# A change to a kernel

A Trainium2 kernel in raw Bass. Each change is traced through the code before it is run; then its result is given, and at the end why.

## The inputs

From the reference program:

~~~python
kernel_name = 'mk_flamingo_gated_d2_seqx_r4_7173f2'
~~~

The reference program's inputs, by name, type and shape:

~~~text
x: float32 [16, 128, 256]
ctx_1024: float32 [16, 128, 256]
mask_Bx1xS2_bk0: bool [16, 1, 128]
g_xattn: float32 [2]
g_ffn: float32 [2]
L0_ffn_Wg: float32 [256, 8]
L0_ffn_W_in: float32 [8, 256, 1024]
L0_ffn_W_out: float32 [8, 512, 256]
L1_xattn_Wq: float32 [256, 256]
L1_xattn_bq: float32 [256]
L1_xattn_Wk: float32 [256, 256]
L1_xattn_bk: float32 [256]
L1_xattn_Wv: float32 [256, 256]
L1_xattn_bv: float32 [256]
L1_ffn_gate_w: float32 [8, 256]
L1_ffn_w1: float32 [8, 256, 1024]
L1_ffn_w2: float32 [8, 1024, 256]
~~~

## The kernel

This version passes the check below. Parts that the changes do not touch are left out, as marked.

~~~python
import math
from contextlib import ExitStack
import numpy as np
import concourse.bass as bass
from concourse import mybir
ALU = mybir.AluOpType
ACT = mybir.ActivationFunctionType
AX = mybir.AxisListType
F32 = mybir.dt.float32
F32R = mybir.dt.float32r
BF16 = mybir.dt.bfloat16
F16 = mybir.dt.float16
# ... lines 13 to 15 left out
P = 128
NB, S, D = 16, 128, 256
T = NB * S
DC = D // P
E, K = 8, 2
QB = 4
NQ = NB // QB
# ... lines 23 to 26 left out
CAP = math.ceil(K * T / E * 1.25)
CT = CAP // P
# ... lines 29 to 33 left out
NA = max(TILES0, 2 * PAIRS1)
# ... lines 35 to 39 left out
PIECES = 4
# ... lines 41 to 58 left out
MAP_BLOCKS = 2
# ... lines 60 to 79 left out
def build(nc, x, ctxt, mask, g_xattn, g_ffn, wg0, w_in, w_out, wq, bq, wk, bk, wvT, wv, bvc, bv, wg1T, w1, w2, cf_d, out):
    with ExitStack() as ctx:
        def sb(name, shape, dt=F32):
            return ctx.enter_context(nc.sbuf_tensor(name, shape, dt))
        def sem(name):
            return ctx.enter_context(nc.semaphore(name))
# ... lines 86 to 94 left out
        vv = sb("vv", [P, NB, D])
        xn = sb("xn", [P, 2, QB, D])
        xT = sb("xT", [P, DC, QN])
        h1 = flat(cT_all[:, :, :])[:, 0:GROUPS * 512]
# ... lines 99 to 103 left out
        hhi, hlo = (sb(n, [P, FB0 * CAP], F32R) for n in ("hhi", "hlo"))
        mask_at = flat(cx[:, 0:QB, :]).bitcast(BF16)
        qT = flat(cx[:, 2 * QB:3 * QB, :]).rearrange("p (c n) -> p c n", c=DC)
# ... lines 107 to 113 stand in the diff
        bqbk = sb("bqbk", [P, DC])
        q_bias = sb("q_bias", [P, DC])
# ... lines 116 to 122 stand in the diff
        tg = sb("tg", [P, 4])
        tg2 = sb("tg2", [P, 1])
        sums = sb("sums", [P, 2, QB])
# ... lines 126 to 163 left out
        def context_at(q):
            return cT_all[:, :, q * QN:(q + 1) * QN]
# ... lines 166 to 173 left out
        PA, PB, PC, PD = psum("PA"), psum("PB"), psum("PC"), psum("PD")
# ... lines 175 to 177 left out
        wvg_psum = PA[:, 0, 0:(DC + 1) * E]
        def c(name):
            return cf[:, CF[name][0]:CF[name][1]]
        ident, decay = c("ident"), c("decay")
        before, ones_b = (cb[:, a:b] for a, b in (CB["before"], CB["ones"]))
# ... lines 183 to 198 left out
        def yk(q, k):
            return ((ys[:, 0:QB, :], ys[:, QB:2 * QB, :]),
                    (xg[:, 2 * CT - QB:2 * CT, :], ring[:, 0:QB * D].rearrange("p (b d) -> p b d", b=QB)))[q % 2][k]
        cf_in, cb_ready, g_in, small_in, mask_in = (sem(n) for n in (
            "cf_in", "cb_ready", "g_in", "small_in", "mask_in"))
        x_in = [sem(f"x_in{q}") for q in range(NQ)]
        ctx_in = [sem(f"ctx_in{q}") for q in range(NQ)]
# ... lines 206 to 212 stand in the diff
        var_ready, sd_ready = sem("var_ready"), sem("sd_ready")
        mean_ready, square_ready = sem("mean_ready"), sem("square_ready")
        ln_ready, root2_ready = sem("ln_ready"), sem("root2_ready")
# ... lines 216 to 227 left out
        win_in, wout_in = [[sem(f"{n}{layer}") for layer in (0, 1)] for n in ("win_in", "wout_in")]
        win_hi, win_lo, wout_hi, wout_lo = [[sem(f"{n}{layer}") for layer in (0, 1)] for n in (
            "win_hi", "win_lo", "wout_hi", "wout_lo")]
        g0_in = [sem(f"g0_in{s}") for s in range(2 * CT)]
        s0_out = [sem(f"s0_out{s}") for s in range(2 * CT)]
        xt0_done, xt0_hi, xt0_lo, hid0_done, gelu_done, hid0_used, h0_hi, h0_lo = (sem(n) for n in (
            "xt0_done", "xt0_hi", "xt0_lo", "hid0_done", "gelu_done", "hid0_used", "h0_hi", "h0_lo"))
        y0_done, y0_evac, ys0_free = sem("y0_done"), sem("y0_evac"), sem("ys0_free")
# ... lines 236 to 252 left out
        EV1 = {at: k + 1 for k, at in enumerate((
            ("cT", 0), ("v", 0), ("xT", 0), ("s", 0), ("w", 0), ("xT", 1), ("xT", 2), ("xT", 3), ("wv", 0),
            ("cT", 1), ("v", 1), ("cT", 2), ("cT", 3), ("v", 2), ("v", 3)))}
# ... lines 256 to 262 stand in the diff
            return context_at(NQ - 1) if q % 2 else xT[:, :, :]
# ... lines 264 to 270 stand in the diff
                if 0 <= q < NQ:
                    EV2[n, q] = len(EV2) + 1
        VAR, COEF, XN = {}, {}, {}
# ... lines 274 to 292 left out
        def piece_in(w, n):
# ... lines 294 to 300 left out
        def y1_at(par, t):
            return (PC, PD)[par][:, t, :]
# ... lines 303 to 308 left out
        def _(sp):
            for q in range(NQ):
                sp.dma_start(xs[:, q * QB:(q + 1) * QB, :],
                             x[q * QB:(q + 1) * QB].rearrange("b p d -> p b d")).then_inc(x_in[q], 16)
                if q == 0:
                    sp.dma_start(cf[:, :], cf_d).then_inc(cf_in, 16)
                sp.dma_start(cx[:, q * QB:(q + 1) * QB, :],
                             ctxt[q * QB:(q + 1) * QB].rearrange("b p d -> p b d")).then_inc(ctx_in[q], 16)
                if q == 0:
# ... lines 318 to 324 stand in the diff
                    for n, w in enumerate((wg0, wg1T)):
                        sp.dma_start(wg[:, n, :, 0:E], w.rearrange("(c p) e -> p c e", p=P)).then_inc(small_in, 16)
            sp.dma_start(wv_rows, wv.rearrange("(c p) d -> p c d", p=P)).then_inc(wv_in, 16)
            sp.dma_start(mask8[:, :], mask.rearrange("b o s -> (b o s)").partition_broadcast(P)).then_inc(mask_in, 16)
            def load(layer, wanted, first):
                src, n = ((w_in_v, w_out_v), (w1_v, w2_v))[layer][1 - first], (DC, (FB0, FB1)[layer])[1 - first]
                dst = raw[:, 0:WIN] if first else raw[:, WIN:WIN + (WOUT0, WOUT1)[layer]]
                sp.dma_start(dst.rearrange("p (c f) -> p c f", c=n), src[wanted])\
                    .then_inc((win_in if first else wout_in)[layer], 16)
            load(0, 0, False)
            sp.wait_ge(zero_ready, 1)
            for n in range(K * NQ):
                sp.dma_start(tiles(y_rows, n * QN, QB), ys[:, 0:QB, :]).then_inc(zero_out, 16)
            for q in range(NQ):
                if q == NQ - 1:
                    sp.wait_ge(ret_done, NQ)
                    load(0, 0, True)
                sp.wait_ge(xn_ready, XN[1, q])
                sp.dma_start(tiles(xn_rows[0], q * QN, QB), xn[:, q % 2]).then_inc(xn_out0[q % 2], 16)
            sp.wait_ge(xt0_done, PAIRS)
            for e in range(1, E):
                for hi, lo, first in ((win_hi[0], win_lo[0], True), (wout_hi[0], wout_lo[0], False)):
                    sp.wait_ge(hi, 2 * e)
                    sp.wait_ge(lo, 2 * e)
                    load(0, e, first)
            def fetch(q):
                for k in range(K):
                    sp.dma_start(yk(q, k), tiles(y_rows, k * T + q * QN, QB)).then_inc(y_in[q], 16)
            for hi, lo, first in ((win_hi[0], win_lo[0], True), (wout_hi[0], wout_lo[0], False)):
                sp.wait_ge(hi, 2 * E)
                sp.wait_ge(lo, 2 * E)
                load(1, 0, first)
            for s in range(2 * CT):
                sp.wait_ge(s0_out[s], 16 * E // 2)
            for q in range(NQ):
                if q >= 2:
                    sp.wait_ge(yk_used, q - 1)
                fetch(q)
            for q in range(NQ):
                sp.wait_ge(pv_used, q + 1)
                sp.dma_start(tiles(out, q * QN, QB), xs[:, q * QB:(q + 1) * QB, :]).then_inc(base_out, 16)
                if q == NQ - 1:
                    sp.wait_ge(gate_rows_ready, 1)
                    sp.dma_start(tiles(xn_rows[1], 0, NB)[:, :, D:DG], gate_rows[:, :, :]).then_inc(gate_out, 16)
                sp.wait_ge(xn_ready, XN[3, q])
                sp.dma_start(tiles(xn_rows[1], q * QN, QB)[:, :, 0:D], xn[:, xn3(q)]).then_inc(xn_out1[xn3(q)], 16)
            sp.wait_ge(tab_ready, 1)
            with sp.Fori(0, PAIRS1) as j:
                changes = sp.value_load(tabi[0:1, TAB_LANDED, bass.ds(j, 1)], min_val=0, max_val=16 * (E + 1))
                with sp.If(changes > 0):
# ... lines 375 to 377 left out
                    for hi, lo, first in ((win_hi[1], win_lo[1], True), (wout_hi[1], wout_lo[1], False)):
                        sp.wait_ge(hi, need)
                        sp.wait_ge(lo, need)
                        load(1, e, first)
        @block.gpsimd
        def _(pool):
            pool.memset(ys[:, 0:QB, :], 0.0).then_inc(zero_ready, 1)
            for t in range(NQ):
# ... lines 386 to 390 left out
                if t == 0:
                    pool.wait_ge(cf_in, 16)
                    pool.wait_ge(small_in, 16 * 9)
                    pool.tensor_tensor(bqbk[:, :], bqk[:, 0, :], bqk[:, 1, :], ALU.mult).then_inc(wide_ready, 1)
                    for k in range(DC):
# ... lines 396 to 402 stand in the diff
            def gather0(e, behind=None):
                for t in range(CT):
                    s = (e % 2) * CT + t
                    if behind is not None:
                        pool.wait_ge(hid0_done, behind * STEPS0 + t + 2)
                    pool.indirect_dma_start(xg[:, s, :], None, xn_rows[0].ap(), bass.IndirectOffsetOnAxis(
                        ap=row_x[:, e % E * CT + t:e % E * CT + t + 1], axis=0)).then_inc(g0_in[s], 16)
                    if behind in (0, 1) and t < QB:
                        value_bias(behind * QB + t)
            def scatter0(e):
                for t in range(CT):
                    s = (e % 2) * CT + t
                    pool.wait_ge(y0_evac, 2 + e * CT + t + 1)
                    pool.indirect_dma_start(y_rows.ap(), bass.IndirectOffsetOnAxis(
                        ap=row_y[:, e * CT + t:e * CT + t + 1], axis=0), ys[:, s, :], None).then_inc(s0_out[s], 16)
                    if e >= 1:
                        pool.wait_ge(s0_out[s - CT if s >= CT else s + CT], 16 * ((e + 1) // 2))
                        pool.sem_inc(ys0_free, 1)
# ... lines 421 to 432 left out
            def share(q):
                pool.wait_ge(y_in[q], 32)
                n = q * QB + QB - 1
                rows = [yk(q, k)[:, QB - 1, :] for k in range(K)]
                for k in range(K):
                    ins = pool.tensor_tensor(rows[k], rows[k], gates[:, k * NB + n:k * NB + n + 1]
                                             .broadcast_to([P, D]), ALU.mult)
                for k in range(K):
                    ins.then_inc(pool_chain, 1)
                    pool.wait_ge(pool_chain, (q - 1) * K + k + 1)
# ... lines 443 to 449 stand in the diff
            early, last = slice(0, NB - QB), slice(NB - QB, NB)
            pool.wait_ge(chosen_ready, 1)
            pool.tensor_tensor(rr[:, 0, early], top[:, early, 1], top[:, early, 0], ALU.subtract)\
# ... lines 453 to 475 left out
            def gate1(p):
                for j in (2 * p, 2 * p + 1):
# ... lines 478 to 483 left out
                    pool.tensor_tensor(at, at, at_row[:, D:D + 1], ALU.add).then_inc(slot_gate_ready, 1)
# ... lines 485 to 519 left out
        def _(act):
# ... lines 521 to 533 left out
            def normalise(n, q, dst):
                act.wait_ge(coef_ready, COEF[n, q])
                for b in range(QB):
                    ins = act.activation(dst[:, b, :], xs[:, q * QB + b, :], ACT.Identity,
                                         scale=rstd[:, place(n, q), b:b + 1], bias=nmr[:, place(n, q), b:b + 1])
                ins.then_inc(xn_ready if n else xn0_ready, 1)
            def context_out(q):
                act.wait_ge(evac_ready, EV1["cT", q])
                act.activation(context_at(q), turned_at(q)[:, :, :], ACT.Copy).then_inc(evac_done, 1)
            def sums_out():
                act.wait_ge(evac_ready, EV1["s", 0])
                act.activation(flat(wg_mean[:, :, :]), wg_sum, ACT.Copy, scale=-1.0 / D).then_inc(evac_done, 1)
            def weights_out():
                act.wait_ge(evac_ready, EV1["w", 0])
                for k in range(DC):
                    act.activation(wqkT[:, k, :], PD[:, 1 - k, 0:D], ACT.Copy)
                    act.activation(q_bias[:, k:k + 1], q_bias_psum[k], ACT.Copy)
                    act.activation(wg[:, 1, k, E:E + 1], key_bias_psum[k], ACT.Copy, scale=SCALE)
                act.activation(row_term[:, :], row_term_psum, ACT.Copy, scale=SCALE).then_inc(evac_done, 1)
            def values_out(q):
                act.wait_ge(evac_ready, EV1["v", q])
                act.activation(flat(vv[:, q * QB:(q + 1) * QB, :]), flat(values_at(q)[:, :, :]), ACT.Copy)\
                    .then_inc(evac_done, 1)
            def rows_out(q):
                act.wait_ge(evac_ready, EV1["xT", q])
# ... lines 559 to 565 stand in the diff
                normalise(1, q, xn[:, q % 2])
            root(0, 0)
            normalise(0, 0, xn0[0])
            context_out(0)
# ... lines 570 to 592 left out
            def win0(e, k):
                act.wait_ge(win_in[0], e * 16 + 16)
                act.activation(whi[:, k * 2 * F0:(k + 1) * 2 * F0], raw[:, k * 2 * F0:(k + 1) * 2 * F0], ACT.Copy)\
                    .then_inc(win_hi[0], 1)
            def wout0(e, k):
                act.wait_ge(wout_in[0], e * 16 + 16)
                act.activation(whi[:, wout_half(k)], raw[:, wout_half(k)], ACT.Copy).then_inc(wout_hi[0], 1)
# ... lines 600 to 602 left out
            def hid0(e, first=False):
                for s in range(STEPS0 + 1):
# ... lines 605 to 611 left out
                    if s >= 1:
                        act.wait_ge(hid0_used, e * STEPS0 + s + 2)
                        act.activation(hid_at(hhi, s - 1), ga[:, (s - 1) % 4, :], ACT.Copy).then_inc(h0_hi, 1)
                    if s in (2, 4) and not first:
                        wout0(e, s // 2 - 1)
            def evac0(par, e, tiles_now):
                for t in tiles_now:
                    act.wait_ge(y0_done, e * CT + t + 1)
                    act.wait_ge(ys0_free, e * CT + t + 1)
                    act.activation(ys[:, par * CT + t, :], PD[:, (par * CT + t) % 2, 0:D], ACT.Copy)\
                        .then_inc(y0_evac, 1)
# ... lines 623 to 637 left out
            act.sem_inc(y0_evac, 2)
# ... lines 639 to 643 left out
            with act.Fori(0, E // 2 - 1) as i:
                for par in (1, 0):
                    e = i * 2 + 2 - par
# ... lines 647 to 661 stand in the diff
            def queries_out(q):
                act.wait_ge(evac2_ready, EV2["qT", q])
                for k in range(DC):
                    ins = act.activation(qT[:, k, :], PB[:, k, :], ACT.Identity, bias=q_bias[:, k:k + 1])
                ins.then_inc(evac2_done, 1)
            def exponents(q):
                act.wait_ge(sc_ready, q + 1)
                for b in range(QB):
                    ins = act.activation(prb[:, b, :], scores_at(q)[:, b * S:(b + 1) * S], ACT.Exp,
                                         bias=att[:, q % 2, 1, b:b + 1], scale=SCALE,
                                         accum_out=att[:, q % 2, 2, b:b + 1])
                ins.then_inc(exp_done, 1)
            def shares_turned(q):
                act.wait_ge(evac2_ready, EV2["pT", q])
                act.activation(pT[:, :, :], PA[:, 1, :].rearrange("p (b s) -> p b s", b=QB), ACT.Copy)\
                    .then_inc(evac2_done, 1)
            def last_norm(q):
# ... lines 679 to 684 stand in the diff
                rows_turned(t)
                if t >= 1:
                    exponents(t - 1)
# ... lines 688 to 702 left out
            def row_sums(q):
# ... lines 704 to 706 left out
                act.activation(mv[:, m, :, 0], sums[:, n - 1, :], ACT.Copy, scale=-1.0 / D).then_inc(mean_ready, 1)
                act.wait_ge(mean_ready, n)
                for b in range(QB):
                    ins = act.activation(junk[:, b, :], xs[:, q * QB + b, :], ACT.Square,
                                         bias=mv[:, m, b, 0:1], accum_out=mv[:, m, b, 1:2])
                ins.then_inc(square_ready, 1)
# ... lines 713 to 722 left out
            for b in range(QB):
                ins = act.activation(rr[:, 1, early + b:early + b + 1], rr[:, 0, early + b:early + b + 1], ACT.Exp,
# ... lines 725 to 805 left out
        def _(dve):
            links = [0]
            def link(ins):
                links[0] += 1
                ins.then_inc(chain, 1)
                dve.wait_ge(chain, links[0])
            def norm_stats(n, q):
                for b in range(QB):
                    ins = dve.bn_stats(stats[:, b, :], xs[:, q * QB + b, :])
                link(ins)
                for b in range(QB):
                    ins = dve.bn_aggr(mv[:, place(n, q), b, :], stats[:, b, :])
# ... lines 818 to 824 left out
            def best_two(src, tiles):
                for b in tiles:
                    ins = dve.max(top[:, b, :], src[:, b, :])
                link(ins)
                for b in tiles:
                    ins = dve.max_index(topi[:, b, :], top[:, b, :], src[:, b, :])
# ... lines 831 to 879 left out
            link(dve.tensor_copy(cb[:, :], cf[:, CF["before"][0]:CF["ones"][1]]))
# ... lines 881 to 891 left out
            def one_hots(layer):
# ... lines 893 to 898 left out
                dve.sem_inc(cum_ready, 1)
# ... lines 900 to 913 left out
            def turned_slots(layer):
# ... lines 915 to 917 left out
                dve.sem_inc(rows_ready, 1)
            slot, real = (PD[:, 0, 128 + n * NA:128 + (n + 1) * NA] for n in range(MAP_BLOCKS))
            def maps(layer, high_slot):
                dve.tensor_tensor(oha, high_slot.unsqueeze(2).broadcast_to([P, NG, NA]),
                                  c("iota_a").unsqueeze(1).broadcast_to([P, NG, NA]), ALU.is_equal)\
# ... lines 923 to 926 left out
                for n in range(MAP_PARTS):
                    at = slice(n * NG // MAP_PARTS, (n + 1) * NG // MAP_PARTS)
                    dve.tensor_tensor(ohb[:, at, :], smi[:, 1, at].unsqueeze(2).broadcast_to([P, NG // MAP_PARTS, P]),
                                      c("iota").unsqueeze(1).broadcast_to([P, NG // MAP_PARTS, P]), ALU.is_equal)\
                        .then_inc(map_ready, 1)
# ... lines 932 to 938 stand in the diff
            pick()
            link(dve.tensor_scalar(sm[:, 1, :], smi[:, 0, :], float(CAP), float(64), ALU.is_ge, ALU.mult))
            link(dve.scalar_tensor_tensor(sm[:, 2, :], eidx[:, :], float(CT), smi[:, 2, :], ALU.mult, ALU.add))
            link(dve.tensor_tensor(sm[:, 3, :], sm[:, 1, :], sm[:, 2, :], ALU.add))
            dve.wait_ge(zero_out, 16 * K * NQ)
            maps(0, sm[:, 3, :])
            link(dve.tensor_tensor(lg[:, :, :], lg[:, :, :], top[:, :, 0:1].broadcast_to([P, NB, E]), ALU.subtract))
            of_token = root_of(1)
            link(dve.tensor_tensor(lg[:, :, :], lg[:, :, :], of_token.unsqueeze(2).broadcast_to([P, NB, E]), ALU.mult))
            link(dve.tensor_tensor(rr[:, 0, :], top[:, :, 1], top[:, :, 0], ALU.subtract))
            link(dve.tensor_tensor(rr[:, 0, :], rr[:, 0, :], of_token, ALU.mult))
            dve.sem_inc(e_arg, 1)
            value_gates(0)
# ... lines 952 to 957 left out
            dve.sem_inc(target0_ready, 1)
            def gates0():
# ... lines 960 to 964 left out
                for k, p in enumerate((rr[:, 3, :], rr[:, 1, :])):
                    ins = dve.tensor_tensor(sm[:, 5, k * NB:(k + 1) * NB], p, sm[:, 4, k * NB:(k + 1) * NB], ALU.mult)
# ... lines 967 to 971 left out
                for k in range(K):
                    ins = dve.tensor_tensor(gates[:, k * NB:(k + 1) * NB], sm[:, 5, k * NB:(k + 1) * NB],
# ... lines 974 to 1017 left out
            dve.sem_inc(h0_lo, 4)
            dve.sem_inc(ys0_free, 2 * CT)
# ... lines 1020 to 1022 left out
            dve.sem_inc(hid0_used, 2)
# ... lines 1024 to 1036 left out
            def split1(before_it, hi_done, done, piece, now=range(PIECES)):
                for n in now:
                    dve.wait_ge(hi_done, before_it + n + 1)
                    low(piece(wlo, n), piece(raw, n), piece(whi, n)).then_inc(done, 1)
            def combine(q):
                dve.wait_ge(y_in[q], 32)
                for k in range(K):
                    for b in range(QB - 1 if q else QB):
                        n = q * QB + b
                        ins = dve.scalar_tensor_tensor(xs[:, n, :], yk(q, k)[:, b, :],
                                                       gates[:, k * NB + n:k * NB + n + 1], xs[:, n, :],
                                                       ALU.mult, ALU.add)
                    link(ins)
                if q:
# ... lines 1051 to 1062 stand in the diff
                quad = slice(q * QB, (q + 1) * QB)
                link(dve.tensor_tensor(lg[:, quad, :], logits[:, quad, 0:E],
                                       sd[:, place(2, q), :].unsqueeze(2).broadcast_to([P, QB, E]), ALU.mult))
                link(dve.tensor_tensor(part_lg[:, :, :], mixed[:, quad, :],
                                       att[:, q % 2, 3, :].unsqueeze(2).broadcast_to([P, QB, E]), ALU.mult))
                dve.sem_inc(lg_used, 1)
                link(dve.tensor_tensor(lg[:, quad, :], lg[:, quad, :], part_lg[:, :, :], ALU.add))
            def attended(q):
                dve.wait_ge(pv_done, q + 1)
                for b in range(QB):
                    xb = xs[:, q * QB + b, :]
                    n = q - NQ + 2
                    ins = dve.scalar_tensor_tensor(xb, PC[:, b // 2, (b % 2) * D:(b % 2 + 1) * D],
                                                   att[:, q % 2, 3, b:b + 1], xb, ALU.mult, ALU.add,
                                                   accum_out=sums[:, n, b:b + 1] if n >= 0 else None)
                link(ins)
                dve.sem_inc(pv_used, 1)
            def row_terms(q):
# ... lines 1081 to 1083 left out
                dve.sem_inc(row_read, 1)
            def highest(q):
# ... lines 1086 to 1088 left out
                link(dve.scalar_tensor_tensor(of[:, 5, :], of[:, 0, :], SCALE, of[:, 4, :], ALU.mult, ALU.add))
                link(dve.scalar_tensor_tensor(of[:, 1, :], of[:, 5, :], -1.0, of[:, 4, :], ALU.mult, ALU.add))
                dve.sem_inc(sc_ready, 1)
# ... lines 1092 to 1095 left out
            def chosen(q):
                best_two(lg, range(q * QB, (q + 1) * QB))
            def joined(q):
# ... lines 1099 to 1115 stand in the diff
                highest(t)
                if t >= 1:
                    shares(t - 1)
# ... lines 1119 to 1132 left out
            dve.sem_inc(chosen_ready, 1)
# ... lines 1134 to 1254 left out
        def _(pe):
            def turn(src, dst=PB):
                for k in range(DC):
                    for b in range(QB):
                        mm = pe.transpose(dst[:, k, b * P:(b + 1) * P], src[:, b, k * P:(k + 1) * P], ident)
                return mm
            def product(dst, lhs, rhs):
                for k, (a, b) in enumerate(zip(lhs, rhs)):
                    mm = pe.matmul(dst, a, b, start=(k == 0), stop=(k == len(lhs) - 1))
                return mm
            def router(layer, q):
# ... lines 1266 to 1273 left out
                for b in range(QB):
                    mm = product(dst[:, b * wide:(b + 1) * wide], [src[:, k, b * P:(b + 1) * P] for k in range(DC)],
# ... lines 1276 to 1283 left out
            def retention(q):
# ... lines 1285 to 1289 left out
                for n in range(2):
                    mm = pe.matmul(retained_at(q)[:, n, :], decay, flat(cx2[:, q % 2, 2 * n:2 * n + 2, :]), start=True, stop=True)
# ... lines 1292 to 1294 left out
            def weights(k):
# ... lines 1296 to 1300 left out
                else:
                    pe.wait_ge(evac_done, EV1["s", 0])
                product(q_bias_psum[k], [w_k[:, m, at] for m in range(DC)], [bqk[:, 0, m:m + 1] for m in range(DC)])
                product(key_bias_psum[k], [w_q[:, m, at] for m in range(DC)], [bqk[:, 1, m:m + 1] for m in range(DC)])
                mm = product(PD[:, 1 - k, 0:D], [w_q[:, m, at] for m in range(DC)], [w_k[:, m, :] for m in range(DC)])
                if k == DC - 1:
                    mm.then_inc(evac_ready, 1)
            def value_weights():
# ... lines 1309 to 1315 left out
                product(wvg_psum[:, DC * E:(DC + 1) * E], [bv_wide[:, m, :] for m in range(DC)],
                        [wg[:, 1, m, 0:E] for m in range(DC)]).then_inc(evac_ready, 1)
            def context(q):
                pe.wait_ge(ctx_in[q], 16)
                if q >= 1:
                    pe.wait_ge(evac_done, EV1["xT", NQ - 1] if q == 1 else EV1["v", 1])
                turn(cx[:, q * QB:(q + 1) * QB, :], turned_at(q)).then_inc(evac_ready, 1)
            def rows(q):
                pe.wait_ge(x1_ready, q + 1)
                pe.wait_ge(evac_done, EV1["xT", q - 1] if q else EV1["cT", 0])
                turn(xs[:, q * QB:(q + 1) * QB, :]).then_inc(evac_ready, 1)
            def values(q):
                pe.wait_ge(evac_done, EV1["cT", q])
                if q == 0:
                    pe.wait_ge(small_in, 16 * 9)
                cT = context_at(q)
# ... lines 1332 to 1338 stand in the diff
                if q >= 2:
                    pe.wait_ge(ret_used, NQ)
# ... lines 1341 to 1352 stand in the diff
            context(0)
            busy(4)
            values(0)
# ... lines 1356 to 1364 left out
            busy(5, PA)
# ... lines 1366 to 1373 left out
            def ranks(layer):
# ... lines 1375 to 1379 left out
                pe.matmul(PD[:, 1, 0:E * NG], ones_b, flat(cum[:, :, :]), start=False, stop=True).then_inc(rank_done, 1)
            def invert(layer):
                pe.wait_ge(slot_ready, layer + 1)
                for g in range(NG):
                    if g % (NG // MAP_PARTS) == 0:
                        pe.wait_ge(map_ready, layer * MAP_PARTS + g // (NG // MAP_PARTS) + 1)
                    mm = pe.matmul(PD[:, 0, 128:128 + MAP_BLOCKS * NA], ohb[:, g, :], rhs_a[:, g, :], start=(g == 0),
# ... lines 1387 to 1397 left out
            def exact(dst, lhs_hi, lhs_lo, rhs_hi, rhs_lo, first=True, last=True):
                n = len(lhs_hi)
                for k in range(n):
                    for a, b in ((lhs_hi, rhs_hi), (lhs_hi, rhs_lo), (lhs_lo, rhs_hi)):
                        mm = pe.matmul(dst, a[k], b[k], start=(first and k == 0 and a is lhs_hi and b is rhs_hi),
                                       stop=(last and k == n - 1 and a is lhs_lo))
                return mm
            def xt0(i, par, e, pair, filler=0):
                if pair == 2:
                    pe.wait_ge(xt0_lo, e * PAIRS + 1)
                for t in tiles_of(pair):
                    s = par * CT + t
                    pe.wait_ge(g0_in[s], i * 16 + 16)
                    for k in range(DC):
                        mm = pe.transpose(bank0(pair)[:, t - tiles_of(pair)[0], k, :], xg[:, s, k * P:(k + 1) * P], ident)
# ... lines 1413 to 1415 left out
            def hid0(i, par, e, width, steps_now):
                for s in steps_now:
# ... lines 1418 to 1422 left out
                    for n in range(2):
                        col = n * F0 + fb * P
                        for k in range(DC):
                            if s == 0 and n == 0:
                                pe.wait_ge(win_lo[0], e * DC + k + 1)
                            mm = exact((PA, PC)[s % 2][:, n, 0:width],
# ... lines 1429 to 1432 left out
            def out0(par, e, width, tiles_now):
                for t in tiles_now:
# ... lines 1435 to 1437 left out
                    pe.wait_ge(y0_evac, e * CT + t + 1)
# ... lines 1439 to 1446 left out
            def expert0(i, par, e):
# ... lines 1448 to 1463 left out
                output(range(1, CT))
# ... lines 1465 to 1467 left out
            with pe.Fori(0, E // 2) as i:
                for par in range(2):
                    expert0(i, par, i * 2 + par)
# ... lines 1471 to 1486 stand in the diff
            def queries(t):
                pe.wait_ge(evac2_done, EV2["xT2", t])
                for m in range(DC):
                    mm = product(PB[:, m, :], [wqkT[:, k, m * P:(m + 1) * P] for k in range(DC)],
                                 [xT[:, k, :] for k in range(DC)])
                mm.then_inc(evac2_ready, 1)
            def shares_turned(q):
                pe.wait_ge(exp_done, q + 1)
                if q >= 1:
                    pe.wait_ge(evac2_done, EV2["pT", q - 1])
                for b in range(QB):
                    mm = pe.transpose(PA[:, 1, b * S:(b + 1) * S], prb[:, b, :], ident)
# ... lines 1499 to 1506 stand in the diff
                pe.matmul(scores_at(t), ident16[:, :], mask_at[:, t * QN:(t + 1) * QN], start=True, stop=False)
                pe.wait_ge(evac2_done, EV2["qT", t])
                for b in range(QB):
                    for k in range(DC):
                        mm = pe.matmul(scores_at(t)[:, b * S:(b + 1) * S], qT[:, k, b * P:(b + 1) * P],
                                       cT[:, k, b * P:(b + 1) * P], start=False,
                                       stop=(b == QB - 1 and k == DC - 1))
                mm.then_inc(sc_done, 1)
            def mixed(q):
# ... lines 1516 to 1518 left out
                for b in range(QB):
                    n = NB * (E + 1) + (q * QB + b) * E
                    mm = pe.matmul(PD[:, 0, n:n + E], pT[:, b, :], vg[:, q * QB + b, :], start=True, stop=True)
                mm.then_inc(lg_done, 1)
            def attended(q):
# ... lines 1524 to 1530 stand in the diff
                mm.then_inc(pv_done, 1)
            for t in range(NQ):
                rows_turned(t)
# ... lines 1534 to 1552 left out
            def xt1(i, par, p, filler=0):
                pe.wait_ge(xt1_lo, p + 1)
                for t in range(2):
# ... lines 1556 to 1559 left out
                    for k in range(DC):
                        mm = pe.transpose(PB[:, par, k * WIDE1 + t * P:k * WIDE1 + (t + 1) * P],
                                          xg1[s][:, k * P:(k + 1) * P], ident)
                mm.then_inc(xt1_done, 1)
            def hid1(par, p, g):
# ... lines 1565 to 1568 left out
                for n in range(2):
                    f = 2 * g + n
                    mm = exact(PA[:, g % 2, n * WIDE1:(n + 1) * WIDE1],
# ... lines 1572 to 1574 left out
            def out1(par, p, g):
# ... lines 1576 to 1579 left out
                for t in range(2):
                    for n in range(2):
# ... lines 1582 to 1585 left out
                        mm = pe.matmul(y1_at(par, t)[:, 0:D], hlo[:, a:a + P], whi[:, at], start=False,
# ... lines 1587 to 1615 left out
def flat(ap):
    return ap.rearrange("p a b -> p (a b)")
# ... lines 1618 to 1645 left out
~~~

## The check

Each version is built for the chip and then run in the instruction-level simulator with its race detector on. The run must end, and the outputs must be finite and agree with the reference within bounds. A version can fail by a data race, a semaphore race, a deadlock, NaN or inf, wrong values, a read of memory that it has not written, or a refusal by the build. The simulator fills memory that was never written with NaN and refuses most reads of bytes that still belong to an earlier tile.

## Change 1, to the kernel above

~~~diff
--- before.py
+++ after.py
@@ -107,7 +107,8 @@
         xg = sb("xg", [P, 2 * CT, D])
         ys = sb("ys", [P, 2 * CT, D])
         mask8 = sb("mask8", [P, NB * S], U8)
-        wqkv = sb("wqkv", [P, 3, DC, D])
+        wqkv = sb("wqkv", [P, 2, DC, D])
+        wvx = sb("wvx", [P, DC, D + E])
         bqk = sb("bqk", [P, 3, DC])
         bvb = sb("bvb", [P, D])
         wg = sb("wg", [P, 2, DC, E + 1])
@@ -116,7 +117,7 @@
         row_term = sb("row_term", [P, 1])
         ident16 = sb("ident16", [P, P], BF16)
         wg_mean = sb("wg_mean", [P, 2, E])
-        wvg = sb("wvg", [P, DC + 1, E])
+        vg_bias = sb("vg_bias", [P, E])
         vg = sb("vg", [P, NB, E])
         part_lg = sb("part_lg", [P, QB, E])
         gts = sb("gts", [P, 4])
@@ -206,7 +207,7 @@
         zero_ready, zero_out = sem("zero_ready"), sem("zero_out")
         sq_ready, ret_done, ret_used = sem("sq_ready"), sem("ret_done"), sem("ret_used")
         evac_ready, evac_done = sem("evac_ready"), sem("evac_done")
-        v_ready = sem("v_ready")
+        v_ready, values2_ready, last_values_out = (sem(n) for n in ("v_ready", "values2_ready", "last_values_out"))
         a_done, row_read = sem("a_done"), sem("row_read")
         wv_in, wg_ready, x1_ready, vg_done, vg_ready = (sem(n) for n in (
             "wv_in", "wg_ready", "x1_ready", "vg_done", "vg_ready"))
@@ -256,7 +257,9 @@
         def retained_at(q):
             return PC if q == NQ - 1 else PA
         def values_at(q):
-            return PB if q == 2 else PC
+            return PC
+        def value_banks(q):
+            return (PA, PB) if q % 2 else (PC, PD)
         def turned_at(q):
             return PA if q == NQ - 1 else PB
         def rows_at(q):
@@ -264,7 +267,7 @@
         def logits_at(q):
             return (PD, PC)[q // 2][:, q % 2, 0:QB * E]
         def vg_at(q):
-            return (PA, PD)[q // 2][:, q % 2, 0:QB * E]
+            return PA[:, q % 2, 0:QB * E]
         EV2 = {}
         for t in range(NQ + 1):
             for n, q in (("xT2", t), ("qT", t), ("pT", t - 1)):
@@ -318,7 +321,8 @@
                     sp.dma_start(gts[:, 0:2], g_xattn.partition_broadcast(P)).then_inc(g_in, 16)
                     sp.dma_start(gts[:, 2:4], g_ffn.partition_broadcast(P)).then_inc(g_in, 16)
                     for n, w in enumerate((wq, wk, wvT)):
-                        sp.dma_start(wqkv[:, n, :, :], w.rearrange("(c p) d -> p c d", p=P)).then_inc(small_in, 16)
+                        sp.dma_start(wqkv[:, n, :, :] if n < 2 else wvx[:, :, 0:D],
+                         w.rearrange("(c p) d -> p c d", p=P)).then_inc(small_in, 16)
                     for n, b in enumerate((bq, bk, bvc)):
                         sp.dma_start(bqk[:, n, :], b).then_inc(small_in, 16)
                     sp.dma_start(bvb[:, :], bv.partition_broadcast(P)).then_inc(small_in, 16)
@@ -396,7 +400,10 @@
                         pool.tensor_tensor(bv_wide[:, k, :], c("ones"), bqk[:, 2, k:k + 1].broadcast_to([P, P]),
                                            ALU.mult).then_inc(wide_ready, 1)
             def value_bias(n):
-                pool.wait_ge(evac_done, EV1["v", n // QB])
+                if n < 2 * QB:
+                    pool.wait_ge(evac_done, EV1["v", n // QB])
+                else:
+                    pool.wait_ge(last_values_out, 1)
                 ins = pool.tensor_tensor(vv[:, n, :], vv[:, n, :], bvb[:, :], ALU.add)
                 if n % QB == QB - 1:
                     ins.then_inc(v_ready, 1)
@@ -443,7 +450,10 @@
                     ins = pool.tensor_tensor(xs[:, n, :], xs[:, n, :], rows[k], ALU.add)
                 ins.then_inc(share_done, 1)
             pool.wait_ge(gates_ready, 1)
-            for q in range(1, NQ):
+            share(1)
+            for n in range(3 * QB, 4 * QB):
+                value_bias(n)
+            for q in range(2, NQ):
                 share(q)
             pool.drain()
             gate_step = (NQ - 1) * K + 1
@@ -559,7 +569,8 @@
                 act.activation(rows_at(q), PB[:, :, :], ACT.Copy).then_inc(evac_done, 1)
             def value_weights_out():
                 act.wait_ge(evac_ready, EV1["wv", 0])
-                act.activation(flat(wvg[:, :, :]), wvg_psum, ACT.Copy).then_inc(evac_done, 1)
+                act.activation(wvx[:, :, D:D + E], wvg_psum[:, 0:DC * E].rearrange("p (c e) -> p c e", e=E), ACT.Copy)
+                act.activation(vg_bias[:, :], wvg_psum[:, DC * E:(DC + 1) * E], ACT.Copy).then_inc(evac_done, 1)
             def normalise1(q):
                 if q >= 2:
                     act.wait_ge(xn_out0[q % 2], 16 * (q // 2))
@@ -647,15 +658,17 @@
                     hid0(e)
                     out0(par, e)
             hid0(E - 1)
-            evac0(1, E - 1, range(CT))
-            context_out(2)
-            context_out(3)
-            act.preload_act_table_set("natural_log_exp_and_others")
             def split1(arrived, count, done, piece, now=range(PIECES)):
                 act.wait_ge(arrived, count)
                 for n in now:
                     act.activation(piece(whi, n), piece(raw, n), ACT.Copy).then_inc(done, 1)
-            split1(win_in[1], 16, win_hi[1], piece_in)
+            for t in range(CT):
+                evac0(1, E - 1, [t])
+                if t < PIECES:
+                    split1(win_in[1], 16, win_hi[1], piece_in, (t,))
+            context_out(2)
+            context_out(3)
+            act.preload_act_table_set("natural_log_exp_and_others")
             def rows_turned(q):
                 act.wait_ge(evac2_ready, EV2["xT2", q])
                 act.activation(xT[:, :, :], PB[:, :, :], ACT.Copy).then_inc(evac2_done, 1)
@@ -679,6 +692,12 @@
                 if q >= 2:
                     act.wait_ge(xn_out1[xn3(q)], 16)
                 normalise(3, q, xn[:, xn3(q)])
+            def last_values(q):
+                act.wait_ge(evac_ready, EV1["v", q])
+                for n in range(2):
+                    ins = act.activation(vv[:, q * QB + 2 * n:q * QB + 2 * n + 2, :], value_banks(q)[n][:, :, 0:D], ACT.Copy)
+                ins.then_inc(last_values_out, 1)
+            last_values(NQ - 1)
             root(2, 0)
             normalise(2, 0, xn[:, 0])
             for t in range(NQ - 1):
@@ -932,7 +951,16 @@
             def value_gates(q):
                 dve.wait_ge(vg_done, q + 1)
                 link(dve.tensor_tensor(vg[:, q * QB:(q + 1) * QB, :], vg_at(q).rearrange("p (b e) -> p b e", e=E),
-                                       wvg[:, DC:DC + 1, :].broadcast_to([P, QB, E]), ALU.add))
+                                       vg_bias[:, :].unsqueeze(1).broadcast_to([P, QB, E]), ALU.add))
+                dve.sem_inc(vg_ready, 1)
+            def wide_gates(q):
+                dve.wait_ge(evac_ready, EV1["v", q])
+                if q == NQ - 1:
+                    dve.wait_ge(last_values_out, 1)
+                for n in range(2):
+                    ins = dve.tensor_tensor(vg[:, q * QB + 2 * n:q * QB + 2 * n + 2, :], value_banks(q)[n][:, :, D:D + E],
+                                            vg_bias[:, :].unsqueeze(1).broadcast_to([P, 2, E]), ALU.add)
+                link(ins)
                 dve.sem_inc(vg_ready, 1)
             one_hots(0)
             dve.wait_ge(rank_done, 1)
@@ -1051,12 +1079,12 @@
                     dve.wait_ge(share_done, q)
             masks()
             split1(0, win_hi[1], win_lo[1], piece_in)
-            value_gates(2)
+            wide_gates(2)
             def values_joined(q):
-                dve.wait_ge(evac_ready, EV1["v", q])
-                dve.tensor_tensor(vv[:, q * QB:(q + 1) * QB, :],
-                                  flat(values_at(q)[:, :, :]).rearrange("p (b d) -> p b d", b=QB),
-                                  bvb[:, :].unsqueeze(1).broadcast_to([P, QB, D]), ALU.add).then_inc(v_ready, 1)
+                for n in range(2):
+                    ins = dve.tensor_tensor(vv[:, q * QB + 2 * n:q * QB + 2 * n + 2, :], value_banks(q)[n][:, :, 0:D],
+                                            bvb[:, :].unsqueeze(1).broadcast_to([P, 2, D]), ALU.add)
+                ins.then_inc(values2_ready, 1)
             def mixed_logits(q):
                 dve.wait_ge(lg_done, NQ + q + 1)
                 dve.wait_ge(root2_ready, q + 1)
@@ -1099,17 +1127,15 @@
                 combine(q)
                 dve.sem_inc(yk_used, 1)
                 norm_stats(2, q)
+            values_joined(2)
             joined(0)
-            value_gates(3)
-            values_joined(2)
+            wide_gates(3)
             coefs(2, 0)
             for t in range(NQ - 1):
                 joined(t + 1)
                 if t >= 2:
                     attended(t - 2)
                 coefs(2, t + 1)
-                if t == 0:
-                    values_joined(3)
                 row_terms(t)
                 if t >= 2:
                     norm_stats(3, t - 2)
@@ -1332,7 +1358,14 @@
                 for b in range(QB):
                     mm = product(values_at(q)[:, b // 2, (b % 2) * D:(b % 2 + 1) * D],
                                  [cT[:, k, b * P:(b + 1) * P] for k in range(DC)],
-                                 [wqkv[:, 2, k, :] for k in range(DC)])
+                                 [wvx[:, k, 0:D] for k in range(DC)])
+                mm.then_inc(evac_ready, 1)
+            def wide_values(q):
+                pe.wait_ge(evac_done, EV1["cT", q])
+                cT = context_at(q)
+                for b in range(QB):
+                    mm = product(value_banks(q)[b // 2][:, b % 2, 0:D + E],
+                                 [cT[:, k, b * P:(b + 1) * P] for k in range(DC)], [wvx[:, k, :] for k in range(DC)])
                 mm.then_inc(evac_ready, 1)
             def rows_router(q):
                 pe.wait_ge(evac_done, max(EV1["xT", q], EV1["w", 0]))
@@ -1341,12 +1374,10 @@
                 router(0, q)
             def value_gates(q, tiles_now=range(QB)):
                 pe.wait_ge(evac_done, max(EV1["cT", q], EV1["wv", 0]))
-                if q >= 2:
-                    pe.wait_ge(y0_evac, 2 + E * CT)
                 cT = context_at(q)
                 for b in tiles_now:
                     mm = product(vg_at(q)[:, b * E:(b + 1) * E], [cT[:, k, b * P:(b + 1) * P] for k in range(DC)],
-                                 [wvg[:, k, :] for k in range(DC)])
+                                 [wvx[:, k, D:D + E] for k in range(DC)])
                 if QB - 1 in tiles_now:
                     mm.then_inc(vg_done, 1)
             retention(0)
@@ -1471,16 +1502,18 @@
             pe.wait_ge(hid0_used, E * STEPS0 + 2)
             context(2)
             context(3)
-            value_gates(2)
-            value_gates(3)
-            values(2)
-            values(3)
-            for n in range(16):
-                pe.matmul(PA[:, 0, 0:P], ident, decay, start=True, stop=True)
+            pe.wait_ge(y0_evac, 2 + E * CT)
+            wide_values(2)
+            wide_values(3)
+            pe.wait_ge(values2_ready, 1)
+            pe.wait_ge(vg_ready, 3)
+            for n in range(32):
+                pe.matmul(PC[:, 0, 0:P], ident, decay, start=True, stop=True)
             def rows_turned(t):
                 pe.wait_ge(xn_ready, XN[2, t])
                 if t == 0:
-                    pe.wait_ge(v_ready, NQ - 1)
+                    pe.wait_ge(last_values_out, 1)
+                    pe.wait_ge(vg_ready, NQ)
                 else:
                     pe.wait_ge(evac2_done, EV2["qT", t - 1])
                 turn(xn[:, 0]).then_inc(evac2_ready, 1)
@@ -1499,8 +1532,6 @@
                 mm.then_inc(evac2_ready, 1)
             def scores(t):
                 pe.wait_ge(pad_ready, 2)
-                if t == 1:
-                    pe.wait_ge(vg_ready, NQ)
                 if t >= 2:
                     pe.wait_ge(exp_done, t - 1)
                 cT = context_at(t)
@@ -1524,7 +1555,7 @@
                 if q >= 1:
                     pe.wait_ge(pv_used, q)
                 else:
-                    pe.wait_ge(v_ready, NQ)
+                    pe.wait_ge(v_ready, NQ - 1)
                 for b in range(QB):
                     mm = pe.matmul(PC[:, b // 2, (b % 2) * D:(b % 2 + 1) * D], pT[:, b, :], vv[:, q * QB + b, :],
                                    start=True, stop=True)
~~~

### Trace

1. The hunks in order.
   - `wqkv` loses its third plane. New `wvx` is [P, 2, 264]. `wvg` becomes `vg_bias` [P, 8].
   - New semaphores are `values2_ready` and `last_values_out`.
   - `values_at` is always PC. `value_banks` gives (PC, PD) for even q and (PA, PB) for odd q. `vg_at` is always PA.
   - SP loads wvT into `wvx[:, :, 0:D]`.
   - Pool: `value_bias` for n >= 8 waits on `last_values_out`, and tiles 12..15 run after `share(1)`.
   - ACT: value weights go to `wvx` columns 256..263 and to `vg_bias`. The last `evac0` is interleaved with the layer 1 split. `last_values(3)` is added.
   - DVE: `wide_gates(2)` and `wide_gates(3)` are added, `values_joined(2)` moves earlier, and `values_joined(3)` goes.
   - PE: `wide_values` replaces values and gates for q = 2, 3. The filler moves to PC with 32 trips. Waits change in `rows_turned`, `scores` and `attended`.

2. Space and shapes. Before: 3·2·256·4 = 6144, plus `wvg` 3·8·4 = 96, is 6240 bytes. After: 4096 + 2·264·4 = 2112, plus 32, is also 6240, so there is no growth. `wvg_psum[:, 0:DC * E]` rearranged is [P, 2, 8], which matches `wvx[:, :, D:D + E]`. Columns 16..23 feed `vg_bias`, the former third plane. The `small_in` count is 3 + 3 + 1 + 2 = 9, as the waits on 16·9 ask.

3. Who writes `wvx` before each read? Columns 0..255 come from SP. `values(0)` waits `small_in` 144 and later values follow on PE. Columns 256..263 come from ACT before the increment that makes `evac_done` 9. The increment sits on the second activation, and ScalarE is strict FIFO. `value_gates(0)` and `value_gates(1)` wait at least 9, while `wide_values(2)` waits 12. While ACT writes columns 256..263, a `values(1)` read covers only `wvx[:, k, 0:D]`, which is disjoint. `vg_bias` has the same producer, and DVE reaches it through `vg_done` or `evac_ready` 14.

4. `EV1` numbering: cT2 = 12, cT3 = 13, v2 = 14, v3 = 15. PE increments `evac_ready` in `context(2)`, `context(3)`, `wide_values(2)`, `wide_values(3)`: 12, 13, 14, 15. ACT raises `evac_done` to 12 and 13 in `context_out`. Nobody raises it for v2 or v3, and the new `value_bias` no longer waits for those: `if n < 2 * QB` keeps only v0 and v1.

5. ACT's interleaving: can `split1` overwrite `whi` while PE reads it? CAP = 640, CT = 5, PIECES = 4. Piece 0 is written after `evac0(1, 7, [0])`, which waits `y0_done` >= 36. On PE the hid0 matmuls of expert 7 are issued before that output tile, and the Trainium skill (TensorE) says matmuls complete in program order. Tiles 1..4 still read the `wout_half` part of `whi`, whereas the in-weights occupy 0:WIN. `piece_in`'s body is left out; its load goes to `raw[:, 0:WIN]`. DVE's write of `wlo` waits `win_hi[1]` n+1, hence also after hid0.

6. Does waiting for `win_in[1]` between tile 0 and tile 1 block? SP issues `load(1, 0, True)` after `win_hi[0]` and `win_lo[0]` reach 16, and both are needed for hid0 of expert 7 anyway. SP's earlier waits for e = 7 ask only 14. So the load arrives without any y0 evacuation of expert 7. `ys0_free` needs 36 for tile 0: 10 initially, plus 25 through expert 5, plus 1 from expert 6. For tile 4 it is 40, from expert 6's fifth scatter. No cycle.

7. PSUM for `wide_values(2)`. Tiles 0, 1 go to PC banks 0, 1 and tiles 2, 3 to PD banks 0, 1, each 264 fp32 columns and one group per bank, so no start flag clears an open group. PD was last read by `evac0`; `pe.wait_ge(y0_evac, 2 + E * CT)` = 42 closes it, since ACT adds 2 and then 40. PC held hidden sums, covered by `hid0_used`.

8. `wide_values(3)` writes PA and PB. Transposed context 3 is in PA and context 2 in PB; `evac_done` >= 13 means both were copied. ACT's `last_values(3)` waits 15 and reads columns 0..255 of all four banks. DVE reads columns 256..263 of the same banks, which would be a collision if concurrent; `dve.wait_ge(last_values_out, 1)` separates them. For q = 2 only DVE reads PC and PD, in its own order, after `evac_ready` 14.

9. The filler writes PC bank 0. It waits `values2_ready` 1 and `vg_ready` 3. `vg_ready` gets 1, 2 from `value_gates` and 3 from `wide_gates(2)`. `values_joined(2)` increments on its second instruction (PD), after the PC one on the same in-order engine. So PC and PD are both drained. While DVE then reads PA and PB in `wide_gates(3)`, PE is in PC only.

10. The first next write to PB is `rows_turned(0)`, behind `last_values_out` 1 and `vg_ready` 4. The wait removed from `scores` at t = 1 was the same `vg_ready` NQ, now taken earlier on the same queue. Wherever `scores_at` lies (its definition is left out), all four tensors have been released by then.

11. Cycle search. PE waits for DVE's `values_joined(2)`. DVE before it: masks, four low pieces behind `win_hi[1]` 4, then `wide_gates(2)` behind PE's 14. PE's 14 needs `y0_evac` 42 and `evac_done` 12, both from ACT with no DVE step after hid0. `vg_ready` 4 needs `joined(0)`, hence `y_in[0]` and SP's fetches, hence Pool's scatters of expert 7, hence `evac0`; none needs PE again. `last_values(3)` needs 15, which needs only ACT's 13.

12. Pool. `share(1)` needs `y_in[1]`, fetched without `yk_used`. `value_bias(12..15)` then waits ACT. `share(2)` needs `yk_used` 1 from `joined(0)`, independent of Pool's position. `pool_chain` is untouched by `value_bias`, so the (q-1)·K+k+1 counts hold. Each core keeps its own partitions of `vv`, and the completion of tile 15 implies the earlier ones.

13. `v_ready` now totals three increments, all on Pool: n = 3, 7, 15. `attended(0)` waits NQ - 1 = 3, which covers quads 0, 1, 3. Quad 2 is covered by `values2_ready`, waited earlier by PE. `vg` is complete at 4 before `mixed`. Bias is added once everywhere: DVE for quad 2, Pool for the rest.

14. Operand legality. The DVE adds have one PSUM input, output fp32 to SBUF, with shapes [P, 2, 256] and [P, 2, 8]. Pool touches SBUF only. The moving operand is 264 wide, within 512.

15. Earlier writing of `vv` quads 2 and 3: might a hidden view use them as scratch? `vv` has its own `sb` call; lines 126 to 163 are left out, so a view there cannot be excluded. Nor can another user of `wqkv` plane 2.

16. Weighing. No printed line yields a fault. The riskiest access is DVE's gate read of PA and PB next to ACT's copy and PE's next transposes; it is closed by `dve.wait_ge(last_values_out, 1)` and by PE's `vg_ready` NQ wait. The forecast is a pass, with residual doubt on hidden aliases.

Verdict before the run: it passes the check (chance of passing: 84 in 100).

### Result

The version passed the check. It also gave the right result on a Trainium2 chip.

## Why change 1 passed

A near version failed with a data race:

~~~text
PsumBankConflict: PSUM bank conflict (core 0): DVE READ(PA) and the earlier Activation READ(PA) both use PSUM bank 0, partitions 0-31, and nothing orders them: the earlier instruction is Activation instruction #301 and engine DVE is only synchronized with Activation instructions through #300.
Prior Instruction I-1958 : ACT Activation wait:S[evac_ready]>=15 out=[dt.float32@vv_set+3072:[[4096, 128], [1, 512]]] in=[dt.float32@PA_set:[[1024, 128], [512, 2], [1, 256]], 0, 1, 0] func=ActivationFunctionType.Copy 
[cut]
~~~

From that version to this one (the hunks that bear on the fault; 4 others are left out):

~~~diff
--- before.py
+++ after.py
@@ -208,5 +208,5 @@
         sq_ready, ret_done, ret_used = sem("sq_ready"), sem("ret_done"), sem("ret_used")
         evac_ready, evac_done = sem("evac_ready"), sem("evac_done")
-        v_ready = sem("v_ready")
+        v_ready, values2_ready, last_values_out = (sem(n) for n in ("v_ready", "values2_ready", "last_values_out"))
         a_done, row_read = sem("a_done"), sem("row_read")
         wv_in, wg_ready, x1_ready, vg_done, vg_ready = (sem(n) for n in (
@@ -690,10 +693,10 @@
                     act.wait_ge(xn_out1[xn3(q)], 16)
                 normalise(3, q, xn[:, xn3(q)])
-            def wide_values_out(q):
+            def last_values(q):
                 act.wait_ge(evac_ready, EV1["v", q])
                 for n in range(2):
                     ins = act.activation(vv[:, q * QB + 2 * n:q * QB + 2 * n + 2, :], value_banks(q)[n][:, :, 0:D], ACT.Copy)
-                ins.then_inc(evac_done, 1)
-            wide_values_out(3)
+                ins.then_inc(last_values_out, 1)
+            last_values(NQ - 1)
             root(2, 0)
             normalise(2, 0, xn[:, 0])
@@ -953,4 +956,6 @@
             def wide_gates(q):
                 dve.wait_ge(evac_ready, EV1["v", q])
+                if q == NQ - 1:
+                    dve.wait_ge(last_values_out, 1)
                 for n in range(2):
                     ins = dve.tensor_tensor(vg[:, q * QB + 2 * n:q * QB + 2 * n + 2, :], value_banks(q)[n][:, :, D:D + E],
@@ -1508,5 +1513,5 @@
                 pe.wait_ge(xn_ready, XN[2, t])
                 if t == 0:
-                    pe.wait_ge(evac_done, EV1["v", 3])
+                    pe.wait_ge(last_values_out, 1)
                     pe.wait_ge(vg_ready, NQ)
                 else:
~~~

The weak point is quad 3. `value_banks(3)` puts values in columns 0 to 255 and gate products in columns 256 to 263 of the same four banks of PA and PB. ACT copies the first part and DVE reads the second. Both wait for `evac_ready` 15, so that wait does not order them against each other. The PSUM page states the rule: two engines must not touch one bank and quadrant together, even at disjoint columns, reads against reads included. The line that keeps it right is `dve.wait_ge(last_values_out, 1)` in `wide_gates`. It is met by the increment on the second activation of `last_values`, and ScalarE is strict FIFO.

The near version lacked that wait. Its message names the DVE read of PA against ACT's Copy with `wait:S[evac_ready]>=15`, input `PA_set`, 256 columns from each of two banks: the first activation of `wide_values_out(3)`.

Quad 2 needs no such wait, since only DVE reads its PC and PD. PE's next use of PA and PB stands behind `pe.wait_ge(last_values_out, 1)` and `pe.wait_ge(vg_ready, NQ)`.

In the near version PE also waited for `evac_done` 15. The hunk of its `values_joined` is left out, so whether the count reached 15 cannot be told from the printed lines.

The trace in hindsight. The forecast was right. Step 8 decided it: it named the shared banks and the closing wait, and the near version's message confirms the hazard.

Step 3 is false in "While ACT writes columns 256..263, a `values(1)` read": `values(1)` waits for `evac_done` 10, past the 9 of that write, so the two cannot overlap.

Step 11 is false in "needs only ACT's 13": `evac_ready` 15 also stands behind `y0_evac` 42 and the earlier `hid0_used` wait. Neither of these needs PE's later work, so the conclusion stands.

Steps 5, 10 and 15 rested partly on left-out lines (`piece_in`, `scores_at`, hidden views). The pass settles those doubts for the simulator, and the correct chip result supports it.

To carry over. When a change packs two results into one PSUM bank and different engines evacuate them, check for a wait between the two readers themselves; a shared wait on the matmul orders neither against the other, and disjoint columns do not help.
